# Start-up phase reordered: layernorm split into two tile groups, per-matrix quantisation thresholds, and the first FFN group interleaved with the remaining transposes

A Trainium2 kernel in raw Bass, reviewed for correctness before it was run.

## The reference

~~~python
import numpy as np
import jax
import jax.numpy as jnp
def _softmax(x, axis=-1):
    return jax.nn.softmax(x, axis=axis)
def _gelu(x):
    return jax.nn.gelu(x, approximate=True)
def _silu(x):
    return jax.nn.silu(x)
def _sigmoid(x):
    return jax.nn.sigmoid(x)
def _layernorm(x, axis=-1, eps=1e-05):
    m = jnp.mean(x, axis=axis, keepdims=True)
    v = jnp.var(x, axis=axis, keepdims=True)
    return (x - m) / jnp.sqrt(v + eps)
def _scatter_add(tgt, idx, src, axis=0):
    return tgt.at[idx].add(src)
def _segment_sum(src, seg, n):
    return jax.ops.segment_sum(src, seg, n)
kernel_name = 'mk_prb_d1_jaxref_r8_60bc6a'
def setup_inputs(seed: int=0):
    np.random.seed(seed)
    _w = jnp.asarray
    def _L0_attn_setup():
        import jax, jax.numpy as jnp
        import numpy as np
        H = 16
        D = 128
        key = jax.random.key(seed)
        k1, k2, k3 = jax.random.split(key, 3)
        B, S, dim = (2, 256, 256)
        x = jax.random.normal(k1, (B, S, dim), dtype=jnp.float32)
        Wqkv = jax.random.normal(k2, ((H + 2 * H) * D, dim), dtype=jnp.float32) * 0.02
        Wout = jax.random.normal(k3, (dim, H * D), dtype=jnp.float32) * 0.02
        return {'x': x, 'Wqkv': Wqkv, 'Wout': Wout}
    _L0_attn_in = _L0_attn_setup()
    def _L0_ffn_setup():
        import jax, jax.numpy as jnp
        import numpy as np
        EPS = 1e-08
        def _quantize(w):
            gamma = jnp.mean(jnp.abs(w))
            return jnp.clip(jnp.round(w / (gamma + EPS)), -1.0, 1.0)
        def _bitlinear(x, w):
            return jnp.matmul(x, _quantize(w).T)
        key = jax.random.key(seed)
        k1, k2, k3, k4 = jax.random.split(key, 4)
        d, h = (256, 704)
        x = jax.random.normal(k1, (4, 256, d), dtype=jnp.float32)
        w1 = jax.random.normal(k2, (h, d), dtype=jnp.float32)
        w2 = jax.random.normal(k3, (h, d), dtype=jnp.float32)
        w3 = jax.random.normal(k4, (d, h), dtype=jnp.float32)
        return {'x': x, 'w1': w1, 'w2': w2, 'w3': w3}
    _L0_ffn_in = _L0_ffn_setup()
    _d = {'L0_attn_x': _L0_attn_in['x'], 'L0_attn_Wqkv': _L0_attn_in['Wqkv'], 'L0_attn_Wout': _L0_attn_in['Wout'], 'L0_ffn_w1': _L0_ffn_in['w1'], 'L0_ffn_w2': _L0_ffn_in['w2'], 'L0_ffn_w3': _L0_ffn_in['w3']}
    _x0 = _d['L0_attn_x']
    _d['L0_attn_x'] = jax.random.normal(jax.random.fold_in(jax.random.key(seed), 1), (1, 2048, 256), dtype=_x0.dtype)
    del _x0
    return _d
def reference(L0_attn_x, L0_attn_Wqkv, L0_attn_Wout, L0_ffn_w1, L0_ffn_w2, L0_ffn_w3):
    def _L0_attn_ref(x, Wqkv, Wout):
        import jax, jax.numpy as jnp
        import numpy as np
        H = 16
        D = 128
        B, S, _ = x.shape
        qkv = jnp.einsum('bsd,ed->bse', x, Wqkv)
        qkv = qkv.reshape(B, S, 3 * H, D)
        q = qkv[:, :, :H]
        k = qkv[:, :, H:2 * H]
        v = qkv[:, :, 2 * H:]
        logits = jnp.einsum('bqhd,bkhd->bhqk', q, k) * D ** (-0.5)
        w = jax.nn.softmax(logits.astype(jnp.float32), axis=-1).astype(logits.dtype)
        out = jnp.einsum('bhqk,bkhd->bqhd', w, v).reshape(B, S, H * D)
        return jnp.einsum('bse,de->bsd', out, Wout)
    def _L0_ffn_ref(x, w1, w2, w3):
        import jax, jax.numpy as jnp
        import numpy as np
        EPS = 1e-08
        def _quantize(w):
            gamma = jnp.mean(jnp.abs(w))
            return jnp.clip(jnp.round(w / (gamma + EPS)), -1.0, 1.0)
        def _bitlinear(x, w):
            return jnp.matmul(x, _quantize(w).T)
        x1 = _bitlinear(x, w1)
        x2 = _bitlinear(x, w2)
        hidden = jax.nn.sigmoid(x1) * x2
        return _bitlinear(hidden, w3)
    x = L0_attn_x
    xn = _layernorm(x, axis=-1)
    x = x + _L0_attn_ref(xn, L0_attn_Wqkv, L0_attn_Wout) + _L0_ffn_ref(xn, L0_ffn_w1, L0_ffn_w2, L0_ffn_w3)
    return x
_drawn_inputs = setup_inputs
def setup_inputs(seed=0):
    import zlib
    import numpy as np
    out = dict(_drawn_inputs(seed))
    spreads = {}
    factors = {'L0_attn_Wqkv': 8.0, 'L0_attn_Wout': 8.0}
    for name, (base, spread) in spreads.items():
        noise = np.random.default_rng([zlib.crc32(name.encode()), seed]).standard_normal(out[name].shape)
        drawn = base * np.exp(spread * noise) if base else spread * noise
        out[name] = jnp.asarray(drawn.astype(out[name].dtype))
    for name, factor in factors.items():
        out[name] = (out[name] * factor).astype(out[name].dtype)
    return out
~~~

## The kernel before

This version passed the check below.

~~~python
import concourse.bass as bass
from concourse import mybir
from contextlib import ExitStack
F32 = mybir.dt.float32
F32R = mybir.dt.float32r
ALU = mybir.AluOpType
ACT = mybir.ActivationFunctionType
AX_X = mybir.AxisListType.X
P = 128
S = 2048
DIM = 256
H = 16
D = 128
FF = 704
C = DIM // P
T = S // P
PAIRS = T // 2
FB = -(-FF // P)
FR = FF - (FB - 1) * P
G = 4
CH = S // G
TG = CH // P
HALF = S // 2
KH = HALF // P
SCALE = float(D) ** -0.5
LN_EPS = 1e-5
Q_EPS = 1e-8
SCORES = EXPS = 2 * T
TRANS = PTH = PTL = 4 * T
PROJ = 8
VALS = 4
YACC = T
def build(nc, x_d, wqkv_d, wo_d, w1_d, w2_d, w3_d, out_d):
    ctx = ExitStack()
    with ctx:
        def sb(name, shape, dt=F32, where=ctx):
            return where.enter_context(nc.sbuf_tensor(name, shape, dt))
        def sem(name):
            return ctx.enter_context(nc.semaphore(name))
        y = sb("y", [P, T, DIM])
        xt_hi = sb("xt_hi", [P, C, S], F32R)
        xt_lo = sb("xt_lo", [P, C, S], F32R)
        with ExitStack() as first:
            xn = sb("xn", [P, T, DIM], where=first)
            below = sb("below", [P, FB * DIM], where=first)
            junk = sb("junk", [P, FB * DIM], where=first)
        k_hi = sb("k_hi", [P, S], F32R)
        k_lo = sb("k_lo", [P, S], F32R)
        q_hi = sb("q_hi", [P, S], F32R)
        q_lo = sb("q_lo", [P, S], F32R)
        v_hi = sb("v_hi", [P, T, D], F32R)
        v_lo = sb("v_lo", [P, T, D], F32R)
        wqkv_raw = sb("wqkv_raw", [P, C, 3 * D])
        wqkv = sb("wqkv", [P, C, 2, 3 * D], F32R)
        wo_raw = sb("wo_raw", [P, DIM])
        wo_hi = sb("wo_hi", [P, DIM], F32R)
        wo_lo = sb("wo_lo", [P, DIM], F32R)
        v_raw = sb("v_raw", [P, 2, 4, 2 * D])
        o_low = sb("o_low", [P, 2 * P])
        o_sum = sb("o_sum", [P, 2 * P])
        o_hi = sb("o_hi", [P, 2 * P], F32R)
        o_lo = sb("o_lo", [P, 2 * P], F32R)
        ident = sb("ident", [P, P])
        zeros = sb("zeros", [P, C, 3 * D])
        zeros_v = zeros[:].rearrange("p c e -> p (c e)")[:, 0:4 * D].rearrange("p (k d) -> p k d", d=D)
        row_max = sb("row_max", [P, T, 2])
        neg_max = sb("neg_max", [P, T])
        row_sum = sb("row_sum", [P, T, 2])
        denom = sb("denom", [P, T])
        inv_denom = sb("inv_denom", [P, T])
        with ExitStack() as early:
            w1_raw = sb("w1_raw", [P, C, FF], where=early)
            w2_raw = sb("w2_raw", [P, C, FF], where=early)
            w3_raw = sb("w3_raw", [P, FB, DIM], where=early)
            w1_q = sb("w1_q", [P, C, FB * P], F32R, early)
            w2_q = sb("w2_q", [P, C, FB * P], F32R, early)
            w3_q = sb("w3_q", [P, FB, DIM], F32R, early)
            ones = sb("ones", [P, P], where=early)
            abs_sum = sb("abs_sum", [P, 3], where=early)
            gamma = sb("gamma", [P, 3], where=early)
            half_gamma = sb("half_gamma", [P, 2, 3], where=early)
            stats = sb("stats", [P, T, 6], where=early)
            mean = sb("mean", [P, T], where=early)
            diff = sb("diff", [P, T], where=early)
            var_eps = sb("var_eps", [P, T], where=early)
            std = sb("std", [P, T], where=early)
            rstd = sb("rstd", [P, T], where=early)
            newton = sb("newton", [P, T], where=early)
            sig = sb("sig", [P, 2, CH], where=early)
            hid = sb("hid", [P, 2, CH], where=early)
            hid_hi = sb("hid_hi", [P, FB, CH], F32R, early)
            hid_lo = sb("hid_lo", [P, FB, CH], F32R, early)
        prob = sb("prob", [P, 2, S])
        pt = sb("pt", [P, 2, T, 4 * P], F32R)
        ps_s = ctx.enter_context(nc.psum_tensor("ps_s", [P, 4, 512], F32))
        ps_t = ctx.enter_context(nc.psum_tensor("ps_t", [P, 2, 512], F32))
        ps_o = ctx.enter_context(nc.psum_tensor("ps_o", [P, 2, 512], F32))
        s_x = [sem(f"x{g}_loaded") for g in range(G)]
        s_w = [sem("w1_loaded"), sem("w2_loaded"), sem("w3_loaded")]
        s_wqkv_in = sem("wqkv_loaded")
        s_wo_in = sem("wo_loaded")
        s_const = sem("constants_ready")
        s_pads = sem("pads_zeroed")
        s_w3_pad = sem("w3_pad_zeroed")
        s_abs = sem("abs_sums_ready")
        s_tot = sem("abs_totals_ready")
        s_gamma = sem("thresholds_step_done")
        s_below = sem("below_ready")
        s_wq = sem("quantised_weights_ready")
        s_ln = sem("layernorm_step_done")
        s_std = sem("std_ready")
        s_xn = sem("normalised_ready")
        s_xtr = sem("normalised_transposed")
        s_xth = sem("xt_high_ready")
        s_xtl = sem("xt_low_ready")
        s_up = sem("ffn_up_done")
        s_sig = sem("sigmoid_ready")
        s_hid = sem("hidden_ready")
        s_hidh = sem("hidden_high_ready")
        s_hidl = sem("hidden_low_ready")
        s_down = sem("ffn_down_done")
        s_wqkv = sem("wqkv_split")
        s_whalf = sem("wqkv_high_ready")
        s_wo = sem("wo_split")
        s_wohalf = sem("wo_high_ready")
        s_proj = sem("keys_queries_done")
        s_projh = sem("keys_queries_high_ready")
        s_projl = sem("keys_queries_low_ready")
        s_val = sem("values_done")
        s_vraw = sem("values_copied")
        s_vsum = sem("values_summed")
        s_vhi = sem("values_high_ready")
        s_vsplit = sem("values_split")
        s_scores = sem("logits_done")
        s_mx = sem("half_max_ready")
        s_nm = sem("neg_max_ready")
        s_exp = sem("exponentials_ready")
        s_tr = sem("transposes_done")
        s_pth = sem("pt_high_ready")
        s_ptl = sem("pt_low_ready")
        s_pv = sem("values_product_done")
        s_olow = sem("low_output_copied")
        s_osum = sem("output_summed")
        s_ohi = sem("output_high_ready")
        s_osp = sem("output_split")
        s_den = sem("denominator_ready")
        s_inv = sem("inverse_ready")
        s_y = sem("projection_done")
        s_yacc = sem("result_added")
        s_out = sem("result_stored")
        block = ctx.enter_context(nc.Block())
        @block.sync
        def _(sp):
            x_v = x_d.rearrange("(t p) c -> p t c", p=P)
            for g in range(G):
                sp.dma_start(y[:, g * TG:(g + 1) * TG, :], x_v[:, g * TG:(g + 1) * TG, :]).then_inc(s_x[g], 16)
            sp.dma_start(w1_raw[:], w1_d.rearrange("(c p) f -> p c f", p=P)).then_inc(s_w[0], 16)
            sp.dma_start(w2_raw[:], w2_d.rearrange("(c p) f -> p c f", p=P)).then_inc(s_w[1], 16)
            sp.dma_start(w3_raw[:, 0:FB - 1, :],
                         w3_d[0:(FB - 1) * P, :].rearrange("(b p) c -> p b c", p=P)).then_inc(s_w[2], 16)
            sp.dma_start(w3_raw[0:FR, FB - 1, :], w3_d[(FB - 1) * P:FF, :]).then_inc(s_w[2], 16)
            sp.dma_start(wqkv_raw[:], wqkv_d[0:1].rearrange("h p c e -> p (h c) e")).then_inc(s_wqkv_in, 16)
            sp.dma_start(wo_raw[:], wo_d[0:1].rearrange("h p c -> p (h c)")).then_inc(s_wo_in, 16)
            with sp.Fori(0, H - 1) as h:
                sp.wait_ge(s_wqkv, h + 1)
                sp.dma_start(wqkv_raw[:],
                             wqkv_d[bass.ds(h + 1, 1)].rearrange("h p c e -> p (h c) e")).then_inc(s_wqkv_in, 16)
                sp.wait_ge(s_wo, h + 1)
                sp.dma_start(wo_raw[:],
                             wo_d[bass.ds(h + 1, 1)].rearrange("h p c -> p (h c)")).then_inc(s_wo_in, 16)
            out_v = out_d.rearrange("(t p) c -> p t c", p=P)
            for p in range(PAIRS):
                sp.wait_ge(s_yacc, YACC * H + 2 * p + 2)
                sp.dma_start(out_v[:, 2 * p:2 * p + 2, :], y[:, 2 * p:2 * p + 2, :]).then_inc(s_out, 16)
            sp.wait_ge(s_out, 16 * PAIRS)
        @block.tensor
        def _(pe):
            def project(first, part, half):
                for bank in (2 * half, 2 * half + 1):
                    col = slice(bank * 512, bank * 512 + 512)
                    n = 0
                    for c in range(C):
                        for w, x in ((0, xt_hi), (0, xt_lo), (1, xt_hi)):
                            last = nc.tensor.matmul(ps_s[:, bank, :], wqkv[:, c, w, part * D:(part + 1) * D],
                                                    x[:, c, col], start=(n == 0), stop=(n == 3 * C - 1))
                            n += 1
                    last.then_inc(s_proj, 1)
            def values(banks, piece):
                for j in range(4):
                    kb = piece * 4 + j
                    dst = banks[:, j // 2, (j % 2) * 2 * D:(j % 2 + 1) * 2 * D]
                    for c in range(C):
                        nc.tensor.matmul(dst.rearrange("p (a d) -> p a d", d=D), xt_hi[:, c, kb * P:(kb + 1) * P],
                                         wqkv[:, c, :, 2 * D:3 * D], start=(c == 0), stop=(c == C - 1),
                                         skip_group_check=True)
                        last = nc.tensor.matmul(dst[:, 0:D], xt_lo[:, c, kb * P:(kb + 1) * P],
                                                wqkv[:, c, 0, 2 * D:3 * D], start=False, stop=(c == C - 1),
                                                skip_group_check=True)
                last.then_inc(s_val, 1)
            def logits(t, half):
                for bank in (2 * half, 2 * half + 1):
                    col = slice(bank * 512, bank * 512 + 512)
                    tile = slice(t * P, (t + 1) * P)
                    nc.tensor.matmul(ps_s[:, bank, :], q_hi[:, tile], k_hi[:, col], start=True, stop=False)
                    nc.tensor.matmul(ps_s[:, bank, :], q_hi[:, tile], k_lo[:, col], start=False, stop=False)
                    last = nc.tensor.matmul(ps_s[:, bank, :], q_lo[:, tile], k_hi[:, col], start=False, stop=True)
                last.then_inc(s_scores, 1)
            def transposes(h, t, half):
                pe.wait_ge(s_exp, EXPS * h + 2 * t + half + 1)
                for bank in (0, 1):
                    if 2 * t + half:
                        pe.wait_ge(s_ptl, PTL * h + 4 * t + 2 * half - 1 + bank)
                    for i in range(4):
                        kb = half * KH + 4 * bank + i
                        last = nc.tensor.transpose(ps_t[:, bank, i * P:(i + 1) * P],
                                                   prob[:, t % 2, kb * P:(kb + 1) * P], ident[:])
                    last.then_inc(s_tr, 1)
            def products(p, half):
                for i in range(KH):
                    kb = half * KH + i
                    nc.tensor.matmul(ps_o[:, p % 2, :], v_hi[:, kb, :], pt[:, p % 2, kb, :],
                                     start=(kb == 0), stop=(kb == T - 1), skip_group_check=True)
                    last = nc.tensor.matmul(ps_o[:, p % 2, 0:2 * P], v_lo[:, kb, :], pt[:, p % 2, kb, 0:2 * P],
                                            start=False, stop=(kb == T - 1), skip_group_check=True)
                if half:
                    last.then_inc(s_pv, 1)
            def out_projection(p):
                for j in range(2):
                    tile = slice(j * P, (j + 1) * P)
                    dst = ps_o[:, p % 2, j * DIM:(j + 1) * DIM]
                    nc.tensor.matmul(dst, o_hi[:, tile], wo_hi[:], start=True, stop=False)
                    nc.tensor.matmul(dst, o_hi[:, tile], wo_lo[:], start=False, stop=False)
                    last = nc.tensor.matmul(dst, o_lo[:, tile], wo_hi[:], start=False, stop=True)
                last.then_inc(s_y, 1)
            def transpose_x(g):
                pe.wait_ge(s_xn, g + 1)
                for c in range(C):
                    if g:
                        pe.wait_ge(s_xtl, C * (g - 1) + c + 1)
                    for j in range(TG):
                        last = nc.tensor.transpose(ps_t[:, c, j * P:(j + 1) * P],
                                                   xn[:, g * TG + j, c * P:(c + 1) * P], ident[:])
                    last.then_inc(s_xtr, 1)
            def ffn_up(g, b, first=False):
                if b >= 2:
                    pe.wait_ge(s_hid, g * FB + b - 1)
                for w, k in ((w1_q, 0), (w2_q, 1)):
                    if first and k:
                        pe.wait_ge(s_wq, 2)
                    n = 0
                    for c in range(C):
                        for x in (xt_hi, xt_lo):
                            last = nc.tensor.matmul(ps_s[:, 2 * (b % 2) + k, :], w[:, c, b * P:(b + 1) * P],
                                                    x[:, c, bass.ds(g * CH, CH)],
                                                    start=(n == 0), stop=(n == 2 * C - 1))
                            n += 1
                last.then_inc(s_up, 1)
            def ffn_down(g):
                for b in range(FB):
                    pe.wait_ge(s_hidl, g * FB + b + 1)
                    for j in range(TG):
                        dst = (ps_t if j < 2 else ps_o)[:, j % 2, 0:DIM]
                        nc.tensor.matmul(dst, hid_hi[:, b, j * P:(j + 1) * P], w3_q[:, b, :],
                                         start=(b == 0), stop=False)
                        last = nc.tensor.matmul(dst, hid_lo[:, b, j * P:(j + 1) * P], w3_q[:, b, :],
                                                start=False, stop=(b == FB - 1))
                last.then_inc(s_down, 1)
            pe.wait_ge(s_const, 1)
            pe.wait_ge(s_abs, 2)
            nc.tensor.matmul(ps_o[:, 0, 0:2], ones[:], abs_sum[:, 0:2], start=True, stop=True).then_inc(s_tot, 1)
            transpose_x(0)
            pe.wait_ge(s_abs, 3)
            nc.tensor.matmul(ps_o[:, 1, 0:1], ones[:], abs_sum[:, 2:3], start=True, stop=True).then_inc(s_tot, 1)
            pe.wait_ge(s_wq, 1)
            pe.wait_ge(s_xtl, C)
            for b in range(FB):
                ffn_up(0, b, b == 0)
                if b + 1 < G:
                    transpose_x(b + 1)
            pe.wait_ge(s_wq, 3)
            pe.wait_ge(s_xtl, C * G)
            ffn_down(0)
            with pe.Fori(1, G) as g:
                for b in range(FB):
                    ffn_up(g, b)
                pe.wait_ge(s_yacc, TG * g)
                ffn_down(g)
            pe.wait_ge(s_hid, G * FB)
            pe.wait_ge(s_wqkv, 1)
            for part in (1, 0):
                for half in (0, 1):
                    if part == 0:
                        pe.wait_ge(s_projl, 2 * half + 2)
                    project(0, part, half)
            pe.wait_ge(s_yacc, YACC)
            def head(h, last_head):
                for t in range(T):
                    for half in (0, 1):
                        if t == 0:
                            pe.wait_ge(s_projl, PROJ * h + 6 + 2 * half)
                        else:
                            pe.wait_ge(s_exp, EXPS * h + 2 * (t - 1) + half + 1)
                        logits(t, half)
                    if t == 0:
                        pe.wait_ge(s_wqkv, h + 1)
                        values(ps_t, 0)
                        pe.wait_ge(s_yacc, YACC * h + 16)
                        values(ps_o, 1)
                    if t >= 1:
                        if t == 1:
                            pe.wait_ge(s_vraw, VALS * h + 1)
                        transposes(h, t - 1, 0)
                    if t == 1:
                        pe.wait_ge(s_vraw, VALS * h + 2)
                        values(ps_o, 2)
                    if t == 2:
                        pe.wait_ge(s_vraw, VALS * h + 3)
                        values(ps_o, 3)
                    if t >= 3 and t % 2:
                        p = (t - 3) // 2
                        if p == 0:
                            pe.wait_ge(s_vraw, VALS * h + 4)
                            pe.wait_ge(s_vsplit, VALS * h + 2)
                        if p >= 2:
                            pe.wait_ge(s_yacc, YACC * h + 16 + 2 * (p - 1))
                        pe.wait_ge(s_ptl, PTL * h + 4 * (2 * p + 1) + 2)
                        products(p, 0)
                    if t >= 4 and t % 2 == 0:
                        p = (t - 4) // 2
                        if p == 0:
                            pe.wait_ge(s_vsplit, VALS * h + 4)
                        pe.wait_ge(s_ptl, PTL * h + 4 * (2 * p + 2))
                        products(p, 1)
                    if t >= 5 and t % 2:
                        p = (t - 5) // 2
                        if p == 0:
                            pe.wait_ge(s_wo, h + 1)
                        pe.wait_ge(s_osp, PAIRS * h + p + 1)
                        out_projection(p)
                    if t >= 1:
                        transposes(h, t - 1, 1)
                if not last_head:
                    pe.wait_ge(s_wqkv, h + 2)
                    for half in (0, 1):
                        pe.wait_ge(s_exp, EXPS * h + 2 * (T - 1) + half + 1)
                        project(h, 1, half)
                transposes(h, T - 1, 0)
                pe.wait_ge(s_ptl, PTL * h + 4 * 14)
                products(6, 1)
                transposes(h, T - 1, 1)
                pe.wait_ge(s_yacc, YACC * h + 16 + 2 * 6)
                products(7, 0)
                pe.wait_ge(s_osp, PAIRS * h + 7)
                out_projection(6)
                pe.wait_ge(s_ptl, PTL * h + 4 * T)
                products(7, 1)
                if not last_head:
                    for half in (0, 1):
                        pe.wait_ge(s_projl, PROJ * (h + 1) + 2 * half + 2)
                        project(h, 0, half)
                pe.wait_ge(s_osp, PAIRS * h + 8)
                out_projection(7)
            with pe.Fori(0, H - 1) as h:
                head(h, False)
            head(H - 1, True)
        @block.scalar
        def _(act):
            act.wait_ge(s_ln, 4)
            nc.scalar.activation(std[:], var_eps[:], ACT.Sqrt).then_inc(s_std, 1)
            def abs_sums(i, w):
                if i:
                    act.wait_ge(s_abs, i)
                n = w.shape[1] * w.shape[2]
                nc.scalar.activation(junk[:, 0:n], w[:].rearrange("p c f -> p (c f)"), ACT.Abs,
                                     accum_out=abs_sum[:, i:i + 1]).then_inc(s_abs, 1)
            def xt_high(g):
                for c in range(C):
                    act.wait_ge(s_xtr, C * g + c + 1)
                    nc.scalar.copy(xt_hi[:, c, g * CH:(g + 1) * CH], ps_t[:, c, :]).then_inc(s_xth, 1)
            def sigmoid(g, b):
                act.wait_ge(s_up, g * FB + b + 1)
                if b >= 2:
                    act.wait_ge(s_hid, g * FB + b - 1)
                nc.scalar.activation(sig[:, b % 2, :], ps_s[:, 2 * (b % 2), :], ACT.Sigmoid).then_inc(s_sig, 1)
            def hidden_high(g, b):
                act.wait_ge(s_hid, g * FB + b + 1)
                nc.scalar.copy(hid_hi[:, b, :], hid[:, b % 2, :]).then_inc(s_hidh, 1)
            act.wait_ge(s_w[0], 16)
            abs_sums(0, w1_raw)
            act.wait_ge(s_w[1], 16)
            abs_sums(1, w2_raw)
            xt_high(0)
            act.wait_ge(s_w[2], 32)
            act.wait_ge(s_w3_pad, 1)
            abs_sums(2, w3_raw)
            for b in range(FB + 1):
                if b < FB:
                    sigmoid(0, b)
                if b + 1 < G:
                    xt_high(b + 1)
                if b >= 1:
                    hidden_high(0, b - 1)
            with act.Fori(1, G) as g:
                for b in range(FB + 1):
                    if b < FB:
                        sigmoid(g, b)
                    if b >= 1:
                        hidden_high(g, b - 1)
            def proj_high(n, dst, bank):
                act.wait_ge(s_proj, n)
                nc.scalar.copy(dst[:, bank * 512:(bank + 1) * 512], ps_s[:, bank, :]).then_inc(s_projh, 1)
            def copy_values(h, banks, piece):
                act.wait_ge(s_val, VALS * h + piece + 1)
                if piece >= 2:
                    act.wait_ge(s_vsplit, VALS * h + piece - 1)
                nc.scalar.copy(v_raw[:, piece % 2].rearrange("p k n -> p (k n)"),
                               banks[:].rearrange("p b n -> p (b n)")).then_inc(s_vraw, 1)
            def pt_high(h, t, half):
                for bank in (0, 1):
                    kb = half * KH + 4 * bank
                    act.wait_ge(s_tr, TRANS * h + 4 * t + 2 * half + bank + 1)
                    nc.scalar.copy(pt[:, (t // 2) % 2, kb:kb + 4, (t % 2) * P:(t % 2 + 1) * P],
                                   ps_t[:, bank, :].rearrange("p (k q) -> p k q", q=P)).then_inc(s_pth, 1)
            def exponential(h, t, half):
                act.wait_ge(s_nm, T * h + t + 1)
                nc.scalar.activation(prob[:, t % 2, half * HALF:(half + 1) * HALF],
                                     ps_s[:, 2 * half:2 * half + 2, :].rearrange("p b n -> p (b n)"), ACT.Exp,
                                     bias=neg_max[:, t:t + 1], scale=SCALE,
                                     accum_out=row_sum[:, t, half:half + 1]).then_inc(s_exp, 1)
            def low_output(h, p):
                act.wait_ge(s_pv, PAIRS * h + p + 1)
                nc.scalar.copy(o_low[:], ps_o[:, p % 2, 2 * P:4 * P]).then_inc(s_olow, 1)
            for bank in range(4):
                proj_high(bank + 1, k_hi, bank)
            for bank in range(4):
                proj_high(bank + 5, q_hi, bank)
            def head(h, last_head):
                for t in range(T):
                    if t >= 5 and t % 2:
                        low_output(h, (t - 5) // 2)
                    if t >= 2:
                        pt_high(h, t - 2, 1)
                    if t in (2, 3):
                        copy_values(h, ps_o, t)
                    if t >= 1:
                        pt_high(h, t - 1, 0)
                    exponential(h, t, 0)
                    exponential(h, t, 1)
                    if t == 0:
                        copy_values(h, ps_t, 0)
                        copy_values(h, ps_o, 1)
                pt_high(h, T - 2, 1)
                if not last_head:
                    for bank in range(4):
                        proj_high(PROJ * (h + 1) + bank + 1, k_hi, bank)
                pt_high(h, T - 1, 0)
                low_output(h, 6)
                pt_high(h, T - 1, 1)
                low_output(h, 7)
                if not last_head:
                    for bank in range(4):
                        proj_high(PROJ * (h + 1) + bank + 5, q_hi, bank)
            with act.Fori(0, H - 1) as h:
                head(h, False)
            head(H - 1, True)
        @block.vector
        def _(dve):
            for t in range(T):
                if t % TG == 0:
                    dve.wait_ge(s_x[t // TG], 16)
                last = nc.vector.bn_stats(stats[:, t, :], y[:, t, :])
            last.then_inc(s_ln, 1)
            dve.wait_ge(s_ln, 1)
            nc.vector.tensor_tensor(mean[:], stats[:, :, 1], stats[:, :, 4], ALU.add)
            nc.vector.tensor_tensor(diff[:], stats[:, :, 1], stats[:, :, 4], ALU.subtract)
            nc.vector.tensor_tensor(var_eps[:], stats[:, :, 2], stats[:, :, 5], ALU.add).then_inc(s_ln, 1)
            dve.wait_ge(s_ln, 2)
            nc.vector.tensor_scalar(mean[:], mean[:], 0.5, None, ALU.mult)
            nc.vector.tensor_tensor(diff[:], diff[:], diff[:], ALU.mult)
            nc.vector.tensor_scalar(var_eps[:], var_eps[:], 1.0 / DIM, LN_EPS, ALU.mult, ALU.add).then_inc(s_ln, 1)
            dve.wait_ge(s_ln, 3)
            nc.vector.scalar_tensor_tensor(out=var_eps[:], in0=diff[:], scalar=0.25, in1=var_eps[:],
                                           op0=ALU.mult, op1=ALU.add).then_inc(s_ln, 1)
            dve.wait_ge(s_std, 1)
            nc.vector.reciprocal(rstd[:], std[:]).then_inc(s_ln, 1)
            dve.wait_ge(s_ln, 5)
            nc.vector.tensor_tensor(newton[:], rstd[:], rstd[:], ALU.mult).then_inc(s_ln, 1)
            dve.wait_ge(s_ln, 6)
            nc.vector.tensor_tensor(newton[:], newton[:], var_eps[:], ALU.mult).then_inc(s_ln, 1)
            dve.wait_ge(s_ln, 7)
            nc.vector.tensor_scalar(newton[:], newton[:], -0.5, 1.5, ALU.mult, ALU.add).then_inc(s_ln, 1)
            dve.wait_ge(s_ln, 8)
            nc.vector.tensor_tensor(rstd[:], rstd[:], newton[:], ALU.mult).then_inc(s_ln, 1)
            dve.wait_ge(s_ln, 9)
            def normalise(g):
                for t in range(g * TG, (g + 1) * TG):
                    last = nc.vector.tensor_scalar(xn[:, t, :], y[:, t, :], mean[:, t:t + 1], rstd[:, t:t + 1],
                                                   ALU.subtract, ALU.mult)
                last.then_inc(s_xn, 1)
            def xt_low(g):
                col = slice(g * CH, (g + 1) * CH)
                for c in range(C):
                    dve.wait_ge(s_xth, C * g + c + 1)
                    nc.vector.tensor_tensor(xt_lo[:, c, col], ps_t[:, c, :], xt_hi[:, c, col], ALU.subtract
                                            ).then_inc(s_xtl, 1)
            def thresholds(n, totals, cols):
                dve.wait_ge(s_tot, n)
                nc.vector.tensor_scalar(gamma[:, cols], totals, 1.0 / (FF * DIM), Q_EPS, ALU.mult, ALU.add
                                        ).then_inc(s_gamma, 1)
                dve.wait_ge(s_gamma, 3 * n - 2)
                nc.vector.tensor_scalar(half_gamma[:, 0, cols], gamma[:, cols], 0.5, None, ALU.mult
                                        ).then_inc(s_gamma, 1)
                nc.vector.tensor_scalar(half_gamma[:, 1, cols], gamma[:, cols], -0.5, None, ALU.mult
                                        ).then_inc(s_gamma, 1)
            def quantise(i, raw, q):
                n = raw.shape[1] * raw.shape[2]
                is_below = below[:, 0:n].rearrange("p (b c) -> p b c", b=raw.shape[1])
                if i:
                    dve.wait_ge(s_wq, i)
                nc.vector.tensor_scalar(is_below, raw[:], half_gamma[:, 1, i:i + 1], None, ALU.is_lt
                                        ).then_inc(s_below, 1)
                dve.wait_ge(s_below, i + 1)
                nc.vector.scalar_tensor_tensor(out=q, in0=raw[:], scalar=half_gamma[:, 0, i:i + 1], in1=is_below,
                                               op0=ALU.is_gt, op1=ALU.subtract).then_inc(s_wq, 1)
            normalise(0)
            thresholds(1, ps_o[:, 0, 0:2], slice(0, 2))
            dve.wait_ge(s_gamma, 3)
            quantise(0, w1_raw, w1_q[:, :, 0:FF])
            xt_low(0)
            quantise(1, w2_raw, w2_q[:, :, 0:FF])
            normalise(1)
            normalise(2)
            thresholds(2, ps_o[:, 1, 0:1], slice(2, 3))
            def hidden(g, b):
                dve.wait_ge(s_sig, g * FB + b + 1)
                if b >= 2:
                    dve.wait_ge(s_hidl, g * FB + b - 1)
                nc.vector.tensor_tensor(hid[:, b % 2, :], ps_s[:, 2 * (b % 2) + 1, :], sig[:, b % 2, :],
                                        ALU.mult).then_inc(s_hid, 1)
            def add_ffn(g):
                dve.wait_ge(s_down, g + 1)
                for j in range(TG):
                    tile = y[:, bass.ds(g * TG + j, 1), :].rearrange("p t c -> p (t c)")
                    nc.vector.tensor_tensor(tile, (ps_t if j < 2 else ps_o)[:, j % 2, 0:DIM], tile,
                                            ALU.add).then_inc(s_yacc, 1)
            for b in range(FB):
                hidden(0, b)
                if b + 1 < G:
                    xt_low(b + 1)
                if b == 0:
                    normalise(G - 1)
                if b == 3:
                    dve.wait_ge(s_gamma, 6)
                    quantise(2, w3_raw, w3_q[:])
            add_ffn(0)
            with dve.Fori(1, G) as g:
                for b in range(FB):
                    hidden(g, b)
                add_ffn(g)
            def proj_low(n, lo, hi, bank):
                col = slice(bank * 512, (bank + 1) * 512)
                dve.wait_ge(s_projh, n)
                nc.vector.tensor_tensor(lo[:, col], ps_s[:, bank, :], hi[:, col], ALU.subtract).then_inc(s_projl, 1)
            def pt_low(h, t, half):
                hi = (t % 2) * P
                lo = 2 * P + hi
                for bank in (0, 1):
                    kb = half * KH + 4 * bank
                    dve.wait_ge(s_pth, PTH * h + 4 * t + 2 * half + bank + 1)
                    nc.vector.tensor_tensor(pt[:, (t // 2) % 2, kb:kb + 4, lo:lo + P],
                                            ps_t[:, bank, :].rearrange("p (k q) -> p k q", q=P),
                                            pt[:, (t // 2) % 2, kb:kb + 4, hi:hi + P], ALU.subtract
                                            ).then_inc(s_ptl, 1)
            def maximum(h, t):
                for half in (0, 1):
                    dve.wait_ge(s_scores, SCORES * h + 2 * t + half + 1)
                    nc.vector.reduce_max(row_max[:, t, half:half + 1],
                                         ps_s[:, 2 * half:2 * half + 2, :].rearrange("p b n -> p (b n)"),
                                         AX_X).then_inc(s_mx, 1)
                dve.wait_ge(s_mx, 2 * T * h + 2 * t + 2)
                nc.vector.tensor_scalar(neg_max[:, t:t + 1], row_max[:, t, 0:1], row_max[:, t, 1:2], -SCALE,
                                        ALU.max, ALU.mult).then_inc(s_nm, 1)
            def output_sum(h, p):
                dve.wait_ge(s_olow, PAIRS * h + p + 1)
                nc.vector.tensor_tensor(o_sum[:], ps_o[:, p % 2, 0:2 * P], o_low[:], ALU.add).then_inc(s_osum, 1)
                dve.wait_ge(s_exp, EXPS * h + 4 * p + 4)
                nc.vector.tensor_tensor(denom[:, 2 * p:2 * p + 2], row_sum[:, 2 * p:2 * p + 2, 0],
                                        row_sum[:, 2 * p:2 * p + 2, 1], ALU.add).then_inc(s_den, 1)
            def inverse(h, p):
                dve.wait_ge(s_den, PAIRS * h + p + 1)
                nc.vector.reciprocal(inv_denom[:, 2 * p:2 * p + 2], denom[:, 2 * p:2 * p + 2]).then_inc(s_inv, 1)
            def result(h, p, j):
                t = 2 * p + j
                dve.wait_ge(s_inv, PAIRS * h + p + 1)
                dve.wait_ge(s_y, PAIRS * h + p + 1)
                nc.vector.scalar_tensor_tensor(out=y[:, t, :], in0=ps_o[:, p % 2, j * DIM:(j + 1) * DIM],
                                               scalar=inv_denom[:, t:t + 1], in1=y[:, t, :],
                                               op0=ALU.mult, op1=ALU.add).then_inc(s_yacc, 1)
            for bank in range(4):
                proj_low(bank + 1, k_lo, k_hi, bank)
            for bank in range(4):
                proj_low(bank + 5, q_lo, q_hi, bank)
            def head(h, last_head):
                for t in range(T):
                    if t >= 5 and t % 2:
                        output_sum(h, (t - 5) // 2)
                    if t >= 2:
                        pt_low(h, t - 2, 1)
                    maximum(h, t)
                    if t >= 1:
                        pt_low(h, t - 1, 0)
                    if t >= 5 and t % 2:
                        inverse(h, (t - 5) // 2)
                    if t >= 6 and t % 2 == 0:
                        result(h, (t - 6) // 2, 0)
                        result(h, (t - 6) // 2, 1)
                pt_low(h, T - 2, 1)
                result(h, 5, 0)
                result(h, 5, 1)
                if not last_head:
                    for bank in range(4):
                        proj_low(PROJ * (h + 1) + bank + 1, k_lo, k_hi, bank)
                pt_low(h, T - 1, 0)
                output_sum(h, 6)
                pt_low(h, T - 1, 1)
                inverse(h, 6)
                output_sum(h, 7)
                result(h, 6, 0)
                result(h, 6, 1)
                inverse(h, 7)
                if not last_head:
                    for bank in range(4):
                        proj_low(PROJ * (h + 1) + bank + 5, q_lo, q_hi, bank)
                result(h, 7, 0)
                result(h, 7, 1)
            with dve.Fori(0, H - 1) as h:
                head(h, False)
            head(H - 1, True)
        @block.gpsimd
        def _(pool):
            nc.gpsimd.memset(ident[:], 0.0).then_inc(s_pads, 1)
            nc.gpsimd.memset(w1_q[:, :, FF:FB * P].bitcast(F32), 0.0).then_inc(s_pads, 1)
            nc.gpsimd.memset(w2_q[:, :, FF:FB * P].bitcast(F32), 0.0).then_inc(s_pads, 1)
            pool.wait_ge(s_pads, 3)
            nc.gpsimd.memset(w3_raw[FR:P, FB - 1, :], 0.0).then_inc(s_w3_pad, 1)
            pool.wait_ge(s_w3_pad, 1)
            nc.gpsimd.memset(ones[:], 1.0).then_inc(s_pads, 1)
            nc.gpsimd.memset(zeros[:], 0.0).then_inc(s_pads, 1)
            pool.wait_ge(s_pads, 5)
            nc.gpsimd.affine_select(out=ident[:], in_=ident[:], compare_op=ALU.not_equal, fill=1.0, base=0,
                                    pattern=[[-1, P]], channel_multiplier=1).then_inc(s_const, 1)
            def split_wqkv(n):
                pool.wait_ge(s_wqkv_in, 16 * n)
                nc.gpsimd.tensor_tensor(wqkv[:, :, 0, :], wqkv_raw[:], zeros[:], ALU.add).then_inc(s_whalf, 1)
                pool.wait_ge(s_whalf, n)
                nc.gpsimd.tensor_tensor(wqkv[:, :, 1, :], wqkv_raw[:], wqkv[:, :, 0, :], ALU.subtract
                                        ).then_inc(s_wqkv, 1)
            def split_wo(n):
                pool.wait_ge(s_wo_in, 16 * n)
                nc.gpsimd.tensor_tensor(wo_hi[:], wo_raw[:], zeros[:, 0, 0:DIM], ALU.add).then_inc(s_wohalf, 1)
                pool.wait_ge(s_wohalf, n)
                nc.gpsimd.tensor_tensor(wo_lo[:], wo_raw[:], wo_hi[:], ALU.subtract).then_inc(s_wo, 1)
            split_wqkv(1)
            split_wo(1)
            with pool.Fori(0, G) as g:
                for b in range(FB):
                    pool.wait_ge(s_hidh, g * FB + b + 1)
                    nc.gpsimd.tensor_tensor(hid_lo[:, b, :], hid[:, b % 2, :], hid_hi[:, b, :],
                                            ALU.subtract).then_inc(s_hidl, 1)
            def head(h, last_head):
                for piece in range(VALS):
                    kb = slice(piece * 4, piece * 4 + 4)
                    v = v_raw[:, piece % 2, :, 0:D]
                    pool.wait_ge(s_vraw, VALS * h + piece + 1)
                    nc.gpsimd.tensor_tensor(v, v, v_raw[:, piece % 2, :, D:2 * D], ALU.add).then_inc(s_vsum, 1)
                    pool.wait_ge(s_vsum, VALS * h + piece + 1)
                    nc.gpsimd.tensor_tensor(v_hi[:, kb, :], v, zeros_v, ALU.add).then_inc(s_vhi, 1)
                    pool.wait_ge(s_vhi, VALS * h + piece + 1)
                    nc.gpsimd.tensor_tensor(v_lo[:, kb, :], v, v_hi[:, kb, :], ALU.subtract).then_inc(s_vsplit, 1)
                for p in range(PAIRS):
                    if p == 1 and not last_head:
                        pool.wait_ge(s_val, VALS * h + 4)
                        split_wqkv(h + 2)
                    pool.wait_ge(s_osum, PAIRS * h + p + 1)
                    nc.gpsimd.tensor_tensor(o_hi[:], o_sum[:], zeros[:, 0, 0:2 * P], ALU.add).then_inc(s_ohi, 1)
                    pool.wait_ge(s_ohi, PAIRS * h + p + 1)
                    nc.gpsimd.tensor_tensor(o_lo[:], o_sum[:], o_hi[:], ALU.subtract).then_inc(s_osp, 1)
                if not last_head:
                    pool.wait_ge(s_y, PAIRS * h + 8)
                    split_wo(h + 2)
            with pool.Fori(0, H - 1) as h:
                head(h, False)
            head(H - 1, True)
def kernel(**inputs):
    import numpy as _np
    import concourse.bacc as _bacc
    from concourse.bass_utils import run_bass_kernel_spmd as _run
    nc = _bacc.Bacc("TRN2", target_bir_lowering=False, num_devices=1)
    wqkv = _np.asarray(inputs["L0_attn_Wqkv"]).reshape(3, H, D, C, P)
    arrays = {
        "x_dram": _np.asarray(inputs["L0_attn_x"]).reshape(S, DIM),
        "wqkv_dram": wqkv.transpose(1, 4, 3, 0, 2).reshape(H, P, C, 3 * D),
        "wo_dram": _np.asarray(inputs["L0_attn_Wout"]).T.reshape(H, P, DIM),
        "w1_dram": _np.asarray(inputs["L0_ffn_w1"]).T,
        "w2_dram": _np.asarray(inputs["L0_ffn_w2"]).T,
        "w3_dram": _np.asarray(inputs["L0_ffn_w3"]).T,
    }
    arrays = {k: _np.ascontiguousarray(v) for k, v in arrays.items()}
    args = [nc.dram_tensor(k, v.shape, F32, kind="ExternalInput").ap() for k, v in arrays.items()]
    args.append(nc.dram_tensor("out_dram", (S, DIM), F32, kind="ExternalOutput").ap())
    build(nc, *args)
    r = _run(nc, [arrays], core_ids=[0])
    return r.results[0]["out_dram"].reshape(1, S, DIM)
~~~

## The change

The change shortens the time before the first FFN matmul. Only the first four token tiles go through statistics, square root and normalisation up front, and w1 and w2 are loaded right behind the first quarter of x. Each weight matrix gets its own abs-total matmul and threshold, so w1 can be quantised before w2 is summed. The other twelve tiles are normalised, transposed and split between the FFN blocks of group 0, and w3 is quantised late in that stretch.

~~~diff
--- before.py
+++ after.py
@@ -22,8 +22,10 @@
 TG = CH // P
 HALF = S // 2
 KH = HALF // P
 SCALE = float(D) ** -0.5
+FIRST_TILES, OTHER_TILES = slice(0, TG), slice(TG, T)
+LN_STEPS = 9
 LN_EPS = 1e-5
 Q_EPS = 1e-8
 SCORES = EXPS = 2 * T
 TRANS = PTH = PTL = 4 * T
@@ -153,10 +155,11 @@
         def _(sp):
             x_v = x_d.rearrange("(t p) c -> p t c", p=P)
             for g in range(G):
                 sp.dma_start(y[:, g * TG:(g + 1) * TG, :], x_v[:, g * TG:(g + 1) * TG, :]).then_inc(s_x[g], 16)
-            sp.dma_start(w1_raw[:], w1_d.rearrange("(c p) f -> p c f", p=P)).then_inc(s_w[0], 16)
-            sp.dma_start(w2_raw[:], w2_d.rearrange("(c p) f -> p c f", p=P)).then_inc(s_w[1], 16)
+                if g == 0:
+                    sp.dma_start(w1_raw[:], w1_d.rearrange("(c p) f -> p c f", p=P)).then_inc(s_w[0], 16)
+                    sp.dma_start(w2_raw[:], w2_d.rearrange("(c p) f -> p c f", p=P)).then_inc(s_w[1], 16)
             sp.dma_start(w3_raw[:, 0:FB - 1, :],
                          w3_d[0:(FB - 1) * P, :].rearrange("(b p) c -> p b c", p=P)).then_inc(s_w[2], 16)
             sp.dma_start(w3_raw[0:FR, FB - 1, :], w3_d[(FB - 1) * P:FF, :]).then_inc(s_w[2], 16)
             sp.dma_start(wqkv_raw[:], wqkv_d[0:1].rearrange("h p c e -> p (h c) e")).then_inc(s_wqkv_in, 16)
@@ -264,20 +267,24 @@
                                          start=(b == 0), stop=False)
                         last = nc.tensor.matmul(dst, hid_lo[:, b, j * P:(j + 1) * P], w3_q[:, b, :],
                                                 start=False, stop=(b == FB - 1))
                 last.then_inc(s_down, 1)
+            def abs_total(i, bank):
+                pe.wait_ge(s_abs, i + 1)
+                nc.tensor.matmul(ps_o[:, bank, 0:1], ones[:], abs_sum[:, i:i + 1], start=True, stop=True
+                                 ).then_inc(s_tot, 1)
             pe.wait_ge(s_const, 1)
-            pe.wait_ge(s_abs, 2)
-            nc.tensor.matmul(ps_o[:, 0, 0:2], ones[:], abs_sum[:, 0:2], start=True, stop=True).then_inc(s_tot, 1)
+            abs_total(0, 0)
             transpose_x(0)
-            pe.wait_ge(s_abs, 3)
-            nc.tensor.matmul(ps_o[:, 1, 0:1], ones[:], abs_sum[:, 2:3], start=True, stop=True).then_inc(s_tot, 1)
+            abs_total(1, 1)
             pe.wait_ge(s_wq, 1)
             pe.wait_ge(s_xtl, C)
             for b in range(FB):
                 ffn_up(0, b, b == 0)
-                if b + 1 < G:
-                    transpose_x(b + 1)
+                if b == 1:
+                    abs_total(2, 0)
+                if b in (2, 3, 5):
+                    transpose_x({2: 1, 3: 2, 5: 3}[b])
             pe.wait_ge(s_wq, 3)
             pe.wait_ge(s_xtl, C * G)
             ffn_down(0)
             with pe.Fori(1, G) as g:
@@ -364,10 +371,11 @@
                 head(h, False)
             head(H - 1, True)
         @block.scalar
         def _(act):
-            act.wait_ge(s_ln, 4)
-            nc.scalar.activation(std[:], var_eps[:], ACT.Sqrt).then_inc(s_std, 1)
+            def square_root(i, part):
+                act.wait_ge(s_ln, LN_STEPS * i + 4)
+                nc.scalar.activation(std[:, part], var_eps[:, part], ACT.Sqrt).then_inc(s_std, 1)
             def abs_sums(i, w):
                 if i:
                     act.wait_ge(s_abs, i)
                 n = w.shape[1] * w.shape[2]
@@ -384,23 +392,27 @@
                 nc.scalar.activation(sig[:, b % 2, :], ps_s[:, 2 * (b % 2), :], ACT.Sigmoid).then_inc(s_sig, 1)
             def hidden_high(g, b):
                 act.wait_ge(s_hid, g * FB + b + 1)
                 nc.scalar.copy(hid_hi[:, b, :], hid[:, b % 2, :]).then_inc(s_hidh, 1)
+            square_root(0, FIRST_TILES)
             act.wait_ge(s_w[0], 16)
             abs_sums(0, w1_raw)
             act.wait_ge(s_w[1], 16)
             abs_sums(1, w2_raw)
             xt_high(0)
             act.wait_ge(s_w[2], 32)
             act.wait_ge(s_w3_pad, 1)
             abs_sums(2, w3_raw)
-            for b in range(FB + 1):
-                if b < FB:
-                    sigmoid(0, b)
-                if b + 1 < G:
-                    xt_high(b + 1)
+            for b in range(FB):
+                sigmoid(0, b)
+                if b == 1:
+                    square_root(1, OTHER_TILES)
                 if b >= 1:
                     hidden_high(0, b - 1)
+                if b in (2, 3):
+                    xt_high(b - 1)
+            xt_high(3)
+            hidden_high(0, FB - 1)
             with act.Fori(1, G) as g:
                 for b in range(FB + 1):
                     if b < FB:
                         sigmoid(g, b)
@@ -464,35 +476,44 @@
                 head(h, False)
             head(H - 1, True)
         @block.vector
         def _(dve):
-            for t in range(T):
-                if t % TG == 0:
-                    dve.wait_ge(s_x[t // TG], 16)
-                last = nc.vector.bn_stats(stats[:, t, :], y[:, t, :])
-            last.then_inc(s_ln, 1)
-            dve.wait_ge(s_ln, 1)
-            nc.vector.tensor_tensor(mean[:], stats[:, :, 1], stats[:, :, 4], ALU.add)
-            nc.vector.tensor_tensor(diff[:], stats[:, :, 1], stats[:, :, 4], ALU.subtract)
-            nc.vector.tensor_tensor(var_eps[:], stats[:, :, 2], stats[:, :, 5], ALU.add).then_inc(s_ln, 1)
-            dve.wait_ge(s_ln, 2)
-            nc.vector.tensor_scalar(mean[:], mean[:], 0.5, None, ALU.mult)
-            nc.vector.tensor_tensor(diff[:], diff[:], diff[:], ALU.mult)
-            nc.vector.tensor_scalar(var_eps[:], var_eps[:], 1.0 / DIM, LN_EPS, ALU.mult, ALU.add).then_inc(s_ln, 1)
-            dve.wait_ge(s_ln, 3)
-            nc.vector.scalar_tensor_tensor(out=var_eps[:], in0=diff[:], scalar=0.25, in1=var_eps[:],
-                                           op0=ALU.mult, op1=ALU.add).then_inc(s_ln, 1)
-            dve.wait_ge(s_std, 1)
-            nc.vector.reciprocal(rstd[:], std[:]).then_inc(s_ln, 1)
-            dve.wait_ge(s_ln, 5)
-            nc.vector.tensor_tensor(newton[:], rstd[:], rstd[:], ALU.mult).then_inc(s_ln, 1)
-            dve.wait_ge(s_ln, 6)
-            nc.vector.tensor_tensor(newton[:], newton[:], var_eps[:], ALU.mult).then_inc(s_ln, 1)
-            dve.wait_ge(s_ln, 7)
-            nc.vector.tensor_scalar(newton[:], newton[:], -0.5, 1.5, ALU.mult, ALU.add).then_inc(s_ln, 1)
-            dve.wait_ge(s_ln, 8)
-            nc.vector.tensor_tensor(rstd[:], rstd[:], newton[:], ALU.mult).then_inc(s_ln, 1)
-            dve.wait_ge(s_ln, 9)
+            def statistics(g):
+                dve.wait_ge(s_x[g], 16)
+                for t in range(g * TG, (g + 1) * TG):
+                    last = nc.vector.bn_stats(stats[:, t, :], y[:, t, :])
+                if g in (0, G - 1):
+                    last.then_inc(s_ln, 1)
+            def variance(i, part):
+                base = LN_STEPS * i
+                dve.wait_ge(s_ln, base + 1)
+                nc.vector.tensor_tensor(mean[:, part], stats[:, part, 1], stats[:, part, 4], ALU.add)
+                nc.vector.tensor_tensor(diff[:, part], stats[:, part, 1], stats[:, part, 4], ALU.subtract)
+                nc.vector.tensor_tensor(var_eps[:, part], stats[:, part, 2], stats[:, part, 5], ALU.add
+                                        ).then_inc(s_ln, 1)
+                dve.wait_ge(s_ln, base + 2)
+                nc.vector.tensor_scalar(mean[:, part], mean[:, part], 0.5, None, ALU.mult)
+                nc.vector.tensor_tensor(diff[:, part], diff[:, part], diff[:, part], ALU.mult)
+                nc.vector.tensor_scalar(var_eps[:, part], var_eps[:, part], 1.0 / DIM, LN_EPS, ALU.mult, ALU.add
+                                        ).then_inc(s_ln, 1)
+                dve.wait_ge(s_ln, base + 3)
+                nc.vector.scalar_tensor_tensor(out=var_eps[:, part], in0=diff[:, part], scalar=0.25,
+                                               in1=var_eps[:, part], op0=ALU.mult, op1=ALU.add).then_inc(s_ln, 1)
+            def inverse_std(i, part):
+                base = LN_STEPS * i
+                dve.wait_ge(s_std, i + 1)
+                nc.vector.reciprocal(rstd[:, part], std[:, part]).then_inc(s_ln, 1)
+                dve.wait_ge(s_ln, base + 5)
+                nc.vector.tensor_tensor(newton[:, part], rstd[:, part], rstd[:, part], ALU.mult).then_inc(s_ln, 1)
+                dve.wait_ge(s_ln, base + 6)
+                nc.vector.tensor_tensor(newton[:, part], newton[:, part], var_eps[:, part], ALU.mult
+                                        ).then_inc(s_ln, 1)
+                dve.wait_ge(s_ln, base + 7)
+                nc.vector.tensor_scalar(newton[:, part], newton[:, part], -0.5, 1.5, ALU.mult, ALU.add
+                                        ).then_inc(s_ln, 1)
+                dve.wait_ge(s_ln, base + 8)
+                nc.vector.tensor_tensor(rstd[:, part], rstd[:, part], newton[:, part], ALU.mult).then_inc(s_ln, 1)
+                dve.wait_ge(s_ln, base + 9)
             def normalise(g):
                 for t in range(g * TG, (g + 1) * TG):
                     last = nc.vector.tensor_scalar(xn[:, t, :], y[:, t, :], mean[:, t:t + 1], rstd[:, t:t + 1],
                                                    ALU.subtract, ALU.mult)
@@ -502,17 +523,19 @@
                 for c in range(C):
                     dve.wait_ge(s_xth, C * g + c + 1)
                     nc.vector.tensor_tensor(xt_lo[:, c, col], ps_t[:, c, :], xt_hi[:, c, col], ALU.subtract
                                             ).then_inc(s_xtl, 1)
-            def thresholds(n, totals, cols):
-                dve.wait_ge(s_tot, n)
-                nc.vector.tensor_scalar(gamma[:, cols], totals, 1.0 / (FF * DIM), Q_EPS, ALU.mult, ALU.add
+            def thresholds(i, bank):
+                col = slice(i, i + 1)
+                dve.wait_ge(s_tot, i + 1)
+                nc.vector.tensor_scalar(gamma[:, col], ps_o[:, bank, 0:1], 1.0 / (FF * DIM), Q_EPS,
+                                        ALU.mult, ALU.add).then_inc(s_gamma, 1)
+                dve.wait_ge(s_gamma, 3 * i + 1)
+                nc.vector.tensor_scalar(half_gamma[:, 0, col], gamma[:, col], 0.5, None, ALU.mult
                                         ).then_inc(s_gamma, 1)
-                dve.wait_ge(s_gamma, 3 * n - 2)
-                nc.vector.tensor_scalar(half_gamma[:, 0, cols], gamma[:, cols], 0.5, None, ALU.mult
+                nc.vector.tensor_scalar(half_gamma[:, 1, col], gamma[:, col], -0.5, None, ALU.mult
                                         ).then_inc(s_gamma, 1)
-                nc.vector.tensor_scalar(half_gamma[:, 1, cols], gamma[:, cols], -0.5, None, ALU.mult
-                                        ).then_inc(s_gamma, 1)
+                dve.wait_ge(s_gamma, 3 * i + 3)
             def quantise(i, raw, q):
                 n = raw.shape[1] * raw.shape[2]
                 is_below = below[:, 0:n].rearrange("p (b c) -> p b c", b=raw.shape[1])
                 if i:
@@ -521,17 +544,18 @@
                                         ).then_inc(s_below, 1)
                 dve.wait_ge(s_below, i + 1)
                 nc.vector.scalar_tensor_tensor(out=q, in0=raw[:], scalar=half_gamma[:, 0, i:i + 1], in1=is_below,
                                                op0=ALU.is_gt, op1=ALU.subtract).then_inc(s_wq, 1)
+            statistics(0)
+            variance(0, FIRST_TILES)
+            inverse_std(0, FIRST_TILES)
             normalise(0)
-            thresholds(1, ps_o[:, 0, 0:2], slice(0, 2))
-            dve.wait_ge(s_gamma, 3)
+            thresholds(0, 0)
             quantise(0, w1_raw, w1_q[:, :, 0:FF])
             xt_low(0)
+            thresholds(1, 1)
             quantise(1, w2_raw, w2_q[:, :, 0:FF])
-            normalise(1)
-            normalise(2)
-            thresholds(2, ps_o[:, 1, 0:1], slice(2, 3))
+            statistics(1)
             def hidden(g, b):
                 dve.wait_ge(s_sig, g * FB + b + 1)
                 if b >= 2:
                     dve.wait_ge(s_hidl, g * FB + b - 1)
@@ -542,17 +566,26 @@
                 for j in range(TG):
                     tile = y[:, bass.ds(g * TG + j, 1), :].rearrange("p t c -> p (t c)")
                     nc.vector.tensor_tensor(tile, (ps_t if j < 2 else ps_o)[:, j % 2, 0:DIM], tile,
                                             ALU.add).then_inc(s_yacc, 1)
-            for b in range(FB):
-                hidden(0, b)
-                if b + 1 < G:
-                    xt_low(b + 1)
-                if b == 0:
-                    normalise(G - 1)
-                if b == 3:
-                    dve.wait_ge(s_gamma, 6)
-                    quantise(2, w3_raw, w3_q[:])
+            hidden(0, 0)
+            statistics(2)
+            statistics(3)
+            variance(1, OTHER_TILES)
+            hidden(0, 1)
+            inverse_std(1, OTHER_TILES)
+            normalise(1)
+            hidden(0, 2)
+            normalise(2)
+            xt_low(1)
+            hidden(0, 3)
+            normalise(3)
+            xt_low(2)
+            hidden(0, 4)
+            thresholds(2, 0)
+            quantise(2, w3_raw, w3_q[:])
+            xt_low(3)
+            hidden(0, 5)
             add_ffn(0)
             with dve.Fori(1, G) as g:
                 for b in range(FB):
                     hidden(g, b)
~~~

## The check

The check is the build for the chip, then a run in the instruction-level simulator with its race detector on. The run must end, and the outputs must be finite and agree with the reference within bounds. The ways it can end:

A. it passes
B. a data race: two accesses to the same memory (SBUF, PSUM or DRAM) that nothing orders, a PSUM bank conflict among them
C. a semaphore race: a wait that different increments can meet, or an increment or clear that is not ordered with a wait and can change what the wait sees
D. deadlock or hang: instructions wait on each other for ever, whether the build finds the cycle, the simulator stops, or the run times out
E. NaN or inf turns up in an output or on the way
F. wrong values: finite, but they differ from the reference by more than the check allows
G. a read of memory that was never written or still holds another tile's data, or an access out of bounds
H. the build refuses the kernel: no space, an operand or instruction that the hardware rules do not allow, or a check of the builder such as low-precision accumulation
I. the chip stops the program with an error

## The review, before the run

Everything from `with pe.Fori(1, G)` onwards is untouched, so the review covers the prologue and the state it hands over.

**Deadlock (largest risk, because four in-order streams were reshuffled).**
- `s_ln`: each part adds 1 (statistics) + 3 (variance) + 5 (inverse), which equals `LN_STEPS = 9`. `statistics` increments only for g = 0 and g = 3, giving 1 and 10. ACT waits for 4 and 13, and the last DVE wait is 18.
- `square_root(1)` sits after `sigmoid(0,1)` on ACT. The value 13 comes from `variance(1)`, which follows only `hidden(0,0)`, and that needs only `s_sig` 1. No cycle.
- `hidden(0,3)` needs `s_sig` 4, and ACT runs `xt_high(1)` before that sigmoid. `xt_high(1)` needs `s_xtr` 4. PE's `transpose_x(1)` needs `s_xn` 2 from `normalise(1)`, which precedes `hidden(0,2)`. Closed.
- `hidden(0,4)` needs `xt_high(2)`, hence `s_xn` 3 and `s_xtl` 4. `normalise(2)` and `xt_low(1)` both precede `hidden(0,3)`.
- `xt_low(3)` precedes `hidden(0,5)` on DVE, and ACT runs `xt_high(3)` before `hidden_high(0, FB - 1)`. `transpose_x(3)` follows `ffn_up(0,5)`, which needs only `s_hid` 4. Closed.
- Pool's `s_hidl` 1 to 4, wanted by `hidden(0,2)` to `hidden(0,5)`, come from `hidden_high(0,0)` to `(0,3)`. Each is issued on ACT before the step that would block it.
- `abs_total(2, 0)` waits for `s_abs` 3, which ACT makes before `sigmoid(0,0)`.

**PSUM.**
- `ps_o` bank 0 is now used twice for totals. DVE reads the first total in `thresholds(0, 0)`, before `quantise(0)` raises `s_wq` to 1. PE passes `pe.wait_ge(s_wq, 1)` well before `abs_total(2, 0)`.
- The second total is read before `s_wq` 3, which PE awaits before `ffn_down(0)` writes `ps_o`. Bank 1 is read before `s_wq` 2, awaited inside the first `ffn_up`.
- `ps_t`: `transpose_x(g)` waits for `s_xtl` at `C * (g - 1) + c + 1`. `xt_low` waits for `s_xth` on the same bank, so ACT and DVE never read one bank together. `ffn_down(0)` waits for `s_xtl` 8.
- `ps_s`: `ffn_up(b)` waits for `s_hid` b-1. That implies the sigmoid and the product two blocks back have finished with both banks.

**Thresholds.** `s_gamma` takes three increments per matrix. The waits are 1/3, 4/6 and 7/9, matching `3 * i + 1` and `3 * i + 3`. `half_gamma` is therefore complete before `quantise` uses it as a pointer scalar.

**Reads of loaded data.** w1, w2 and w3 reach DVE through ACT's DMA wait, then `s_abs`, then `s_tot`. Moving the two DMAs changes no semaphore. Each quarter of x is awaited in `statistics(g)`, before `normalise(g)` reads it again.

**Same-engine hazards.** The bn_stats of groups 1 and 2 carry no increment. They precede group 3's last one on the same engine, whose increment is awaited before `variance(1)`. The old loop relied on the same pattern. `mean`, `diff`, `std`, `rstd` and `newton` work on disjoint columns 0:4 and 4:16.

**Reused SBUF.** `k_hi`/`k_lo` lie over `xn`, and `q_hi`/`q_lo` over `below` and `junk`. `prob`/`pt` lie over the early buffers. PE has passed `s_xn` 4, `s_wq` 3, `s_abs` 3, `s_hidl` `G * FB` and `s_hid` `G * FB` before `project`, so the later writers follow every early use. `hid` and `sig` keep their two-block waits. Entry to g = 1 is covered because `ffn_down(0)` waits for `s_hidl` 6.

**Shapes and numerics.** `stats[:, part, 1]` is [P, 4] or [P, 12], like its partners. One-column abs totals were already used for w3. The arithmetic per element is unchanged, so quantisation decisions should not move. No SBUF or PSUM allocation was added.

**Least trusted place:** the DVE order from `hidden(0, 0)` to `hidden(0, 5)` against ACT's loop. Every wait there is met by an earlier step.

Chances: A 93%, B 2%, C 1%, D 2%, E 0.3%, F 0.7%, G 0.5%, H 0.4%, I 0.1%.

Forecast: A.

## The result

The version passed the check.

## Why

The pass agrees with the order of the PE, ACT and DVE streams as counted below; Pool's program did not change. The slips named here were not run.

**Second square root.** ACT issues `square_root(1, OTHER_TILES)` right after `sigmoid(0,1)`, where it waits for `s_ln` 13.
- DVE reaches 13 with `statistics(3)` (10) and `variance(1, OTHER_TILES)` (11 to 13). Both sit between `hidden(0, 0)` and `hidden(0, 1)`, and `hidden(0, 0)` needs only `s_sig` 1.
- Had ACT kept the old loop, `xt_high(1)` would have come directly after `sigmoid(0,0)`, ahead of the second square root. It would wait for `transpose_x(1)`, which waits for `s_xn` 2 from `normalise(1)`. That needs `s_std` 2, which would still lie behind ACT's own wait: a deadlock.

**Late transposes.** The last turn decides.
- In code order DVE has `hidden(0, 4)`, `thresholds(2, 0)`, `quantise(2, ...)`, `xt_low(3)`, `hidden(0, 5)`.
- ACT has `sigmoid(0,5)`, `hidden_high(0,4)`, `xt_high(3)`, `hidden_high(0, FB - 1)`.
- `hidden_high(0,4)` waits for `s_hid` 5, which `hidden(0, 4)` has already supplied, so `xt_high(3)` can run and `xt_low(3)` gets `s_xth` 7 and 8.
- Moving `xt_low(3)` above `hidden(0, 4)` would leave DVE waiting on `s_xth` 7 while ACT waits on `s_hid` 5.

**Bank 0 of `ps_o`, used for two totals.** The first total is read in `thresholds(0, 0)`, ahead of `quantise(0, ...)` in DVE order.
- PE passes `pe.wait_ge(s_wq, 1)` before `abs_total(2, 0)` overwrites the bank.
- `abs_total(1, 1)` is issued before that wait, and it uses bank 1. In bank 0 it would have raced, because `transpose_x(0)` waits only for `normalise(0)`, which precedes the threshold read, and `s_abs` 2 comes from ACT.

**Bank 1 and the down projection.** Bank 1 is read before `s_wq` 2, and the third total before `s_wq` 3. PE awaits `s_wq` 3 before `ffn_down(0)` writes `ps_o`.

**`ps_t`.** `transpose_x(g)` waits `s_xtl` at `C * (g - 1) + c + 1` per bank. PE awaits `C * G` = 8 before `ffn_down(0)` reuses both banks.

**Counts.**
- `s_ln` takes 1 + 3 + 5 = 9 per part, which is `LN_STEPS`. The guard `if g in (0, G - 1)` keeps groups 1 and 2 from counting. Without it the second part's waits could be met too early by extra increments.
- `s_gamma` takes three per matrix, matching `3 * i + 1` and `3 * i + 3`.

**Partial statistics.** The wait on `s_ln` 10 covers the bn_stats of groups 1 and 2 only through same-engine order before group 3's last instruction. The earlier version, which passed, covered sixteen tiles the same way.

**Values.** Each column gets the same arithmetic as before. Columns 0:4 and 4:16 of `mean`, `diff`, `var_eps`, `std`, `rstd` and `newton` are disjoint.

**What is not settled.** One pass shows that this order ends and agrees within bounds. It does not say which waits have slack, how large the numerical margin is, or whether the start-up became faster. No timing is shown.

## On a chip

A simulator pass leaves open whether each `s_ln` increment also covers the preceding DVE instructions that carry none, such as the `mean` and `diff` ops before `var_eps`. The Trainium skill's "VectorE: DVE Perf Modes" page measured stale same-engine reads where no semaphore stood between two ops, and reports that a semaphore or one intervening DVE op removed them in the cases measured. Here a wait and at least one DVE op stand between each such write and its reader. No chip run is shown.

## The review in hindsight

The forecast was right. The deciding step was walking the late transposes against ACT's loop: "`xt_low(3)` precedes `hidden(0,5)` on DVE, and ACT runs `xt_high(3)` before `hidden_high(0, FB - 1)`". That, with the `s_ln` count of 13 for the second square root, closes the cycles that the reordering could most easily have made.

The treatment of `ps_o` bank 0 was also decisive, because it found the order in a wait that exists for another purpose: "PE passes `pe.wait_ge(s_wq, 1)` well before `abs_total(2, 0)`".

The review could have added why `abs_total(1, 1)` must not use bank 0, and that `hidden_high(0,4)` stands ahead of `xt_high(3)` and is met by `hidden(0, 4)`. Neither omission changes its conclusion.

## What to carry to other kernels

When work is moved between in-order engine streams, write each stream's new order side by side and check, for every wait, that its producer is not behind a wait the waiter must itself satisfy. When a PSUM bank is given a second use, find the wait that follows the first reader; here it was the `s_wq` wait, raised by later work on the reading engine. When one pass is split into parts that share a semaphore, recount the increments per part, including steps that must not increment.
